# A change to a kernel

A Trainium2 kernel in raw Bass. Each change is traced through the code before it is run; then its result is given, and at the end why.

## The inputs

From the reference program:

~~~python
kernel_name = 'mk_gnn_preln_d4_gnn_r8_08bdc2'
~~~

The reference program's inputs, by name, type and shape:

~~~text
x: float32 [12500, 128]
src: int32 [212500]
dst: int32 [212500]
edge_attr_16: float32 [212500, 16]
L0_gnn_W1: float32 [128, 128]
L0_gnn_a_src1: float32 [4, 32]
L0_gnn_a_dst1: float32 [4, 32]
L0_gnn_b1: float32 [128]
L0_gnn_W2: float32 [128, 128]
L0_gnn_a_src2: float32 [1, 128]
L0_gnn_a_dst2: float32 [1, 128]
L0_gnn_b2: float32 [128]
L1_gnn_eW1: float32 [272, 128]
L1_gnn_eb1: float32 [128]
L1_gnn_eW2: float32 [128, 128]
L1_gnn_eb2: float32 [128]
L1_gnn_nW1: float32 [256, 128]
L1_gnn_nb1: float32 [128]
L1_gnn_nW2: float32 [128, 128]
L1_gnn_nb2: float32 [128]
L2_gnn_W1: float32 [128, 128]
L2_gnn_b1: float32 [128]
L2_gnn_g1: float32 [128]
L2_gnn_be1: float32 [128]
L2_gnn_W2: float32 [128, 128]
L2_gnn_b2: float32 [128]
L2_gnn_g2: float32 [128]
L2_gnn_be2: float32 [128]
L2_gnn_Wf: float32 [128, 128]
L2_gnn_bf: float32 [128]
L3_gnn_gamma: float32 [128]
L3_gnn_beta: float32 [128]
L3_gnn_W_self: float32 [128, 128]
L3_gnn_W_neigh: float32 [128, 128]
L3_gnn_b: float32 [128]
~~~

## The kernel

This version passes the check below. Parts that the changes do not touch are left out, as marked.

~~~python
from contextlib import ExitStack
import concourse.bass as bass
from concourse import mybir
F32 = mybir.dt.float32
I32 = mybir.dt.int32
BF16 = mybir.dt.bfloat16
ALU = mybir.AluOpType
ACT = mybir.ActivationFunctionType
AX_X = mybir.AxisListType.X
P = 128
N = 12500
E = 212500
D = 128
NT = (N + P - 1) // P
NP = NT * P
WIN = NP + P
ROW = 1664
G = ROW // P
K = G * P
EP = K * P
LAST = E - (P - 1) * ROW
GRP = 7
GW = GRP * P
NG = NT // GRP
HALF = 8
EI = K // (2 * HALF)
KE = (E + P - 1) // P
BT = 32
NBT = K // BT
# ... lines 30 to 35 stand in the diff
BW = P
NB = NP // BW
RW = D + 4
RQ = 4
KT = 1764
LR = 8
NT_B = (KT + P - 1) // P
NQ = KT // RQ
RB = K // HALF
FILL, FILL_AT_ONCE = 7, 6
class Signal:
    def __init__(self, sem, at):
        self.sem, self.at = sem, at
    def after(self, n):
        return n + self.at
    def passed(self, n):
        self.at += n
def build(nc, t, out, stop=99):
    ctx = ExitStack()
    with ctx:
        ctx.enter_context(nc.allow_non_contiguous_dma(reason="columns of one element a row, all short"))
# ... lines 57 to 59 left out
        def sig(name, lead=LEAD):
            signals.append(Signal(ctx.enter_context(nc.semaphore(name)), lead))
            return signals[-1]
# ... lines 63 to 68 left out
        ald_e = dram("ald_e", (K * HEADS, P))
# ... lines 70 to 75 left out
        base_d = dram("base_d", (NT_B * P,), I32)
        part_d = dram("part_d", (P, NP))
        dst_d = dram("dst_d", (K, P), I32)
        attr_d = dram("attr_d", (EP, 16))
        whole_rows = [dram(f"whole_rows{a}", (NP + 2 * K, D)) for a in range(2)]
        eb_i_d = dram("eb_i_d", (G, P), I32)
        piece_d = dram("piece_d", (2 * K,), I32)
# ... lines 83 to 86 left out
        same_d = dram("same_d", (P, ROW))
# ... lines 88 to 90 left out
        srcT = sb("srcT", [P, K + BT], I32)
        locT = sb("locT", [P, K])
        ebi = sb("ebi", [1, K], I32)
# ... lines 94 to 102 left out
        piece_idx = sb("piece_idx", [P, 2 * G], I32)
        bcol = sb("bcol", [P, 8])
        idx = sb("idx", [P, 2 * HALF], I32)
        first_at = sb("first_at", [P, 1], I32)
        start_i = sb("start_i", [P, NT], I32)
# ... lines 108 to 110 left out
        st6 = sb("st6", [P, 5 * P])
# ... lines 112 to 117 left out
        def hslot(n):
            return hs[:, n * ROW:(n + 1) * ROW]
        def fslot(n):
            return F[:, n * ROW:(n + 1) * ROW]
        row = lambda ap: ap.rearrange("(a n) -> a n", a=1)
# ... lines 123 to 127 left out
        summed = sig("summed")
# ... lines 129 to 134 left out
        achain = sig("achain")
        loads = sig("loads")
        loads2 = sig("loads2")
        stores = sig("stores")
        pe_a = sig("pe_a")
        pe_b = sig("pe_b")
        pe_c = sig("pe_c")
        act_a = sig("act_a")
        act_b = sig("act_b")
        act_c = sig("act_c")
        dve_a = sig("dve_a")
        dve_b = sig("dve_b")
        dve_c = sig("dve_c")
        brought = sig("brought")
        pe_t, pe_z, pe_m, pe_d = (sig(n) for n in ("pe_t", "pe_z", "pe_m", "pe_d"))
        turned_in, z2_ready, h1_ready, msg_ready, slot_ready, slot_picked, counted = (
            sig(n) for n in ("turned_in", "z2_ready", "h1_ready", "msg_ready", "slot_ready", "slot_picked", "counted"))
        pe_s = sig("pe_s")
        win_in = [sig(f"win_in{a}", 0) for a in range(LR)]
        packed, turned, loc_rows, softmax_step, exped, w_turned, w_ready, ends_kept, pieces_kept, ald_in = (
            sig(n) for n in ("packed", "turned", "loc_rows", "softmax_step", "exped", "w_turned", "w_ready", "ends_kept",
# ... lines 156 to 161 stand in the diff
                                    "row"))
        tallied, totals, begun, chained = (sig(n) for n in ("tallied", "totals", "begun", "chained"))
        p_in = [sig(f"p_in{b}") for b in range(2)]
        base_found, base_out = sig("base_found"), sig("base_out")
        loc_in, wins_in, attr_in = ([sig(f"{n}{a}", 0) for a in range(3)] for n in ("loc_in", "wins_in", "attr_in"))
        hot_ready, attr_turned, attrT_in, u_made, u_out, loc_packed, edge_clear, rec_clear, lns_in, normed_in = (
            sig(n) for n in ("hot_ready", "attr_turned", "attrT_in", "u_made", "u_out", "loc_packed", "edge_clear", "rec_clear",
                             "lns_in", "normed_in"))
        order_in = sig("order_in")
        index_in = [sig(f"index_in{n}") for n in range(2)]
        fetched = [[sig(f"fetched{n}_{m}") for m in range(4)] for n in range(2)]
        weights_in, rows_read, starts_ready, sent_back, tile_heads, ends_in_rows, own_counts = (
            sig(n) for n in ("weights_in", "rows_read", "starts_ready", "sent_back", "tile_heads", "ends_in_rows", "own_counts"))
        ex_zero, dve_p, act_c2 = (sig(n) for n in ("ex_zero", "dve_p", "act_c2"))
        spread = sig("spread", 0)
        picked = sig("picked", 0)
        half_in = [sig(f"half_in{b}", 0) for b in range(2)]
        half_out = [sig(f"half_out{b}") for b in range(2)]
        more_in = [sig(f"more_in{b}") for b in range(4)]
        def linker(eng, s=chain):
            def link(ins):
# ... lines 183 to 192 left out
        dstI, srcI = hslot(0).bitcast(I32), hslot(1).bitcast(I32)
        dstF, srcF, locF = hslot(2), hslot(3), hslot(4)
        same = hslot(6)
        used = [7 * ROW]
# ... lines 197 to 200 left out
        tally_h, tally_x, tile_idx = in_slot7(NT), in_slot7(NT), in_slot7(NT).bitcast(I32)
        heads_T, beyond = in_slot7(P).bitcast(I32), in_slot7(2)
# ... lines 203 to 206 left out
        ends_flat, piece_no, piece_to, piece_i = small(0), small(1), small(2), small(3).bitcast(I32)
# ... lines 208 to 212 left out
        rows = wk[:, 28 * P:28 * P + 2 * GRP * P].bitcast(I32)
        first_f = st6[:, P:P + G]
        first_i, lo_i, lo_f, hi_f = (st6[:, P + 16 * n:P + 16 * n + G] for n in range(1, 5))
# ... lines 216 to 218 left out
        with nc.Block() as block:
            @block.gpsimd
            def _(pool):
                nc.gpsimd.iota(st6[:, 0:P].bitcast(I32), pattern=[[1, P]], base=0, channel_multiplier=0).then_inc(brought.sem, 1)
                nc.gpsimd.iota(sm[:, 0:NT].bitcast(I32), pattern=[[P, NT]], base=0, channel_multiplier=1).then_inc(brought.sem, 1)
                nc.gpsimd.iota(piece_i, pattern=[[1, 2 * G]], base=0, channel_multiplier=2 * G).then_inc(brought.sem, 1)
            @block.sync
            def _(sp):
                sp.wait_ge(dve_b.sem, dve_b.after(4))
                srcf, dstf = t["src"], t["dst"]
                def in_rows(buf, ap, done):
                    for p0, p1 in ((0, 112), (112, 127)):
                        sp.dma_start(buf[p0:p1, :], ap[p0 * ROW:p1 * ROW].rearrange("(p j) -> p j", j=ROW)).then_inc(done.sem, 16)
                    sp.dma_start(buf[127:128, 0:LAST], flat(ap[127 * ROW:E])).then_inc(done.sem, 16)
                in_rows(dstI, dstf, loads)
                sp.dma_start(prevI[1:P, :], dstf[0:127 * ROW].rearrange("(p j) -> p j", j=ROW)[:, ROW - 1:ROW]).then_inc(loads.sem, 16)
                sp.dma_start(idx[0:P - 1, 1:2], dstf[LAST:E].rearrange("(p j) -> p j", j=ROW)[:, ROW - LAST:ROW - LAST + 1]).then_inc(loads.sem, 16)
# ... lines 236 to 240 left out
                sp.dma_start(xs[0:N - (NT - 1) * P, (NT - 1) * D:NT * D], t["x"][(NT - 1) * P:N, :]).then_inc(x_in.sem, 16)
                sp.wait_ge(loads.sem, loads.after(16 * 6))
            @block.scalar
            def _(act):
                act.wait_ge(dve_b.sem, dve_b.after(5))
                act.dma_start(first_W, t["L0_gnn_W1"]).then_inc(weights_in.sem, 16)
                for n, name in enumerate(("L0_gnn_a_src1", "L0_gnn_a_dst1")):
# ... lines 248 to 251 left out
            def _(v):
                link = linker(v)
                v.memset(dstI[96:128, LAST:], N).then_inc(dve_b.sem, 1)
                v.memset(srcI[96:128, LAST:], N).then_inc(dve_b.sem, 1)
# ... lines 256 to 259 left out
                link(v.tensor_copy(iota_row[:, :], st6[:, 0:P].bitcast(I32)))
                link(v.tensor_copy(sm[:, NT:2 * NT], sm[:, 0:NT].bitcast(I32)))
                link(v.tensor_copy(pcol[:, :], sm[:, NT:NT + 1]))
                v.tensor_scalar(bounds, iota_row[:, 0:NB], float(BW), BW - 0.5, ALU.mult, ALU.add)
                v.memset(below[:, 0:1], float(-ROW))
# ... lines 265 to 269 left out
                v.memset(F[:, 0:4 * ROW], 0.0)
# ... lines 271 to 274 left out
                link(v.tensor_copy(first_i.bitcast(I32), first_f))
                link(v.tensor_scalar(lo_i.bitcast(I32), first_i.bitcast(I32), P - 1, None, ALU.bitwise_and))
                link(v.tensor_copy(lo_f, lo_i.bitcast(I32)))
# ... lines 278 to 311 left out
        def row_stats(v, src, q):
            for j in range(GRP):
                c = q * GRP + j
                v.bn_stats(st6[:, bass.ds(c * 6, 6)], src[:, bass.ds(c * D, D)]).then_inc(dve_s.sem, 1)
        def stats_of(v, src, q):
            for j in range(GRP):
                c = q * GRP + j
                v.bn_stats(st6[:, c * 6:c * 6 + 6], src[:, c * D:(c + 1) * D]).then_inc(dve_s.sem, 1)
        def mean_and_rstd(v, act_done, stats_here=True):
            st = st6[:, 0:NT * 6].rearrange("p (i s) -> p i s", s=6)
            col = lambda n: st[:, :, n:n + 1].rearrange("p i s -> p (i s)")
# ... lines 323 to 326 left out
            v.tensor_tensor(a, col(1), col(4), ALU.add)
            v.tensor_tensor(b, col(1), col(4), ALU.subtract)
            link(v.tensor_tensor(rstd[:, :], col(2), col(5), ALU.add))
# ... lines 330 to 339 left out
        def norm_on_act(act, src, dst, q, func, done):
            for c in range(q * GRP, (q + 1) * GRP):
                last = act.activation(dst[:, c * D:(c + 1) * D], src[:, c * D:(c + 1) * D], func,
                                      scale=rstd[:, c:c + 1], bias=nmr[:, c:c + 1])
            last.then_inc(done.sem, 1)
        def layer_norm(src, dst, have_stats=False, next_stats=False, loading=()):
            on_dve = [] if next_stats else [q for q in range(NG) if q % 2]
            with nc.Block() as block:
# ... lines 348 to 354 left out
                def _(v):
                    if not have_stats:
                        with v.Fori(0, NG) as i:
                            row_stats(v, src, i)
                    mean_and_rstd(v, act_a)
                    for n, q in enumerate(on_dve):
                        sg, dg = (group(a[:, q * GW:(q + 1) * GW]) for a in (src, dst))
# ... lines 362 to 365 left out
                    if next_stats:
                        for q in range(NG):
                            v.wait_ge(act_c.sem, act_c.after(q + 1))
                            for j in range(GRP):
                                c = q * GRP + j
                                last = v.bn_stats(st6[:, c * 6:c * 6 + 6], dst[:, c * D:(c + 1) * D])
                                last.then_inc(dve_s.sem, 1)
                @block.scalar
                def _(act):
# ... lines 375 to 377 left out
                    for q in range(NG):
                        if q not in on_dve:
                            norm_on_act(act, src, dst, q, ACT.Relu, act_c)
# ... lines 381 to 392 left out
        def rows_of(table, q):
            at_q = slice(q * GW, (q + 1) * GW) if isinstance(q, int) else bass.ds(q * GW, GW)
            return table[at_q, 0:D].rearrange("(i p) f -> p i f", p=P)
        def project(weight, table, from_f=False, bias=None, scale=False, init_f=False, al=None, heads=0,
# ... lines 397 to 403 left out
            with nc.Block() as block:
# ... lines 405 to 448 left out
                if al is not None:
                    @block.gpsimd
                    def _(pool):
                        for i in range(NT):
                            n = min(P, N + 1 - i * P)
                            if i % GRP == 0:
                                pool.wait_ge(dve_b.sem, dve_b.after(i // GRP + 1))
                            pool.indirect_dma_start(ex, bass.IndirectOffsetOnAxis(start_i[0:n, i:i + 1], 0),
# ... lines 457 to 508 left out
                def _(sp):
# ... lines 510 to 515 left out
                    for q in range(NG):
# ... lines 517 to 519 left out
                        if al is not None:
                            sp.dma_start(table[q * GW:(q + 1) * GW, :].rearrange("(i p) f -> p i f", p=P), in_rows(q % 2))\
                                .then_inc(half_out[q % 2].sem, 16)
                        else:
                            sp.dma_start(rows_of(table, q), group(ost[q % 2])).then_inc(half_out[q % 2].sem, 16)
# ... lines 525 to 549 left out
        QUAD = 4
# ... lines 551 to 558 left out
        def first_nodes(k0):
            return nc.values_load_multi_w_load_instructions(
                ebi[0:1, k0:k0 + HALF], engines=[mybir.EngineType.DVE], min_val=0, max_val=NP,
                skip_runtime_bounds_check_because="dst holds node numbers")[1]
# ... lines 563 to 566 left out
        index_lists = [ald[0:QUAD, n * P:(n + 1) * P].bitcast(I32) for n in range(2)]
        single_rows = [st6[:, 0:QUAD * P], wk[:, 34 * P:38 * P]]
        def fetch_rows(eng, engine, table, quads, n, between=None):
            for m, g in enumerate(quads):
                if m > 0:
                    eng.wait_ge(summed.sem, summed.after(quads[m - 1] + 1))
                eng.dma_start(index_lists[n], t["src"][g * QUAD * P:(g + 1) * QUAD * P].rearrange("(u e) -> u e", e=P))\
                    .then_inc(index_in[n].sem, 16)
                eng.wait_ge(index_in[n].sem, index_in[n].after(16 * (m + 1)))
                for u in range(QUAD):
                    for e0 in range(0, P, HALF):
                        at_row = nc.values_load_multi_w_load_instructions(
                            index_lists[n][u:u + 1, e0:e0 + HALF], engines=[engine], min_val=0, max_val=N,
                            skip_runtime_bounds_check_because="src holds node numbers")[1]
                        for e in range(HALF):
                            eng.dma_start(single_rows[n][e0 + e:e0 + e + 1, u * P:(u + 1) * P], table[bass.ds(at_row[e], 1), 0:D])\
# ... lines 583 to 585 left out
        def aggregate(table, loading=(), pe_beside=None, dve_beside=None, act_program=None, last_load=None):
            NH, NQD, NBK, W4 = K // HALF, K // QUAD, 6, QUAD * P
            tiles_of = lambda g: min(QUAD, KE - g * QUAD)
            singles = [BY_SP, () if act_program is not None else BY_ACT]
            gathers_in = lambda g: 0 if any(g in quads for quads in singles) else tiles_of(g)
            gathered_upto = lambda g: 16 * sum(gathers_in(h) for h in range(g % 4, g + 1, 4))
            zeros = wk[0:1, 4 * HALF * P:4 * HALF * P + W4 // 2].bitcast(BF16)
            with nc.Block() as block:
                @block.sync
                def _(sp):
                    for dst, src in loading:
                        sp.dma_start(dst, src).then_inc(loads.sem, 16)
                    fetch_rows(sp, mybir.EngineType.SP, table, singles[0], 0, last_load)
# ... lines 599 to 601 left out
                def _(pool):
                    for g in range(NQD):
                        if g % 2 == 0 and g >= 4:
                            pool.wait_ge(summed.sem, summed.after(g - 2))
                        for u in range(gathers_in(g)):
                            k = g * QUAD + u
                            pool.indirect_dma_start(gbuf[g % 4 * QUAD + u], None, table, bass.IndirectOffsetOnAxis(srcT[:, edges_of(k)], 0))\
                                .then_inc(gathered[g % 4].sem, 16)
                @block.tensor
                def _(pe):
                    for g in range(NQD):
                        if g % 2 == 0:
                            ahead = nc.values_load_multi_w_load_instructions(
                                ebi[0:1, g * QUAD:(g + 2) * QUAD], engines=[mybir.EngineType.PE], min_val=0, max_val=3 * P,
                                skip_runtime_bounds_check_because="dst holds every node in order")[1]
# ... lines 617 to 624 left out
                        for n, quads in enumerate(singles):
                            if g in quads:
                                m = quads.index(g)
# ... lines 628 to 631 left out
                        for u in range(tiles_of(g)):
                            j = (g * QUAD + u) % (2 * HALF)
                            at = g % NBK * W4
                            to = PS[:, at:at + P] if u == 0 else PS[:, bass.ds(ahead[g % 2 * QUAD + u] + at, P)]
                            last = pe.matmul(to, rows[u], onehot[j], start=False, stop=u == tiles_of(g) - 1, skip_group_check=True)
                        last.then_inc(summed.sem, 1)
# ... lines 638 to 641 left out
                else:
                    @block.scalar
                    def _(act):
                        fetch_rows(act, mybir.EngineType.Activation, table, singles[1], 1)
                @block.vector
                def _(v):
                    def make(h):
                        if h >= 2:
                            v.wait_ge(summed.sem, summed.after(2 * h - 2))
# ... lines 651 to 656 left out
                    for g in range(NQD):
                        if g % 8 == 0:
                            starts = nc.values_load_multi_w_load_instructions(
                                ebi[0:1, g * QUAD:(g + 8) * QUAD:QUAD], engines=[mybir.EngineType.DVE], min_val=0, max_val=NP,
                                skip_runtime_bounds_check_because="dst holds node numbers")[1]
                        cols = F[:, bass.ds(starts[g % 8], W4)]
                        v.wait_ge(summed.sem, summed.after(g + 1))
# ... lines 664 to 670 left out
            for a, s in enumerate(gathered[0:4]):
                s.passed(16 * sum(gathers_in(g) for g in range(a, NQD, 4)))
            for n, quads in enumerate(singles):
                index_in[n].passed(16 * len(quads))
                for m in range(len(quads)):
                    fetched[n][m].passed(16 * QUAD * P)
            summed.passed(NQD)
# ... lines 678 to 680 left out
        def attention(heads, table, ald_table, ex, whole_rows, next_columns=None, fills=None, sums_from=None):
            R = heads * BT
            TW = D + heads
            HALF_ROW = ROW // 2
            held = [F[:, h * ROW:(h + 1) * ROW] for h in range(heads)]
            same = F[:, ROW * HEADS:ROW * (HEADS + 1)]
            raw = [F[:, ROW * (HEADS + 1):ROW * (HEADS + 1) + HALF_ROW * heads], wk[:, P:P + HALF_ROW * heads]]
            alh = wk[:, 0:heads]
            gt = [hs[:, s * BT * TW:(s + 1) * BT * TW].rearrange("p (j f) -> p j f", f=TW) for s in range(2)]
# ... lines 690 to 695 left out
            pack_al, pack_loc, loc_r, ald_r, z, t1, p_r, w_r, same_r = (in_wk(P) for _ in range(9))
            md, cut_r, w_c, ends = in_wk(2 * P), in_wk(P + 1), in_wk(P), in_wk(NBT * 4)
            m_r, d_r = md[:, 0:P], md[:, P:2 * P]
            heads_of = lambda a: a[:, 0:R].rearrange("p (h j) -> p h j", j=BT)
            w_psum = lambda s: bank(6 + s, P)
            def gather(pool, n, j):
                pool.indirect_dma_start(gt[n % 2][:, j, :], None, table,
                                        bass.IndirectOffsetOnAxis(srcT[:, n * BT + j:n * BT + j + 1], 0)).then_inc(half_in[n % 2].sem, 16)
            with nc.Block() as block:
                @block.gpsimd
                def _(pool):
                    pool.indirect_dma_start(alh, None, ald_table,
                                            bass.IndirectOffsetOnAxis(first_at[:, 0:1], 0)).then_inc(picked.sem, 16)
                    for j in range(BT):
                        gather(pool, 0, j)
                @block.scalar
                def _(act):
                    for m in range(2):
                        act.dma_start(raw[m], ex.rearrange("(p m j) h -> m p (j h)", p=P, m=2)[m]).then_inc(ald_in.sem, 16)
                @block.sync
                def _(sp):
                    sp.dma_start(same, same_d).then_inc(loads2.sem, 16)
                    rows = ald_e[0:K * heads, :].rearrange("(g u h j) c -> u h j g c", u=P // BT, h=heads, j=BT)
                    for h in range(heads):
                        sp.wait_ge(dve_a.sem, dve_a.after(h + 1))
                        for u in range(P // BT):
                            sp.dma_start(rows[u, h], held[h][u * BT:(u + 1) * BT, :].rearrange("j (g c) -> j g c", c=P))\
                                .then_inc(stores.sem, 16)
                    sp.wait_ge(stores.sem, stores.after(16 * heads * (P // BT)))
                @block.vector
                def _(v):
                    v.wait_ge(loads2.sem, loads2.after(16))
                    v.wait_ge(picked.sem, picked.after(16))
                    v.wait_ge(ald_in.sem, ald_in.after(32))
# ... lines 730 to 734 left out
                            ins = v.tensor_tensor_scan(held[h][:, at], same[:, at], ad, start, ALU.mult, ALU.add)
                            if m == 0:
                                ins.then_inc(dve_b.sem, 1)
                                v.wait_ge(dve_b.sem, dve_b.after(h + 1))
                            else:
                                ins.then_inc(dve_a.sem, 1)
            loads2.passed(16)
            picked.passed(16)
            ald_in.passed(32)
            dve_a.passed(heads)
            dve_b.passed(heads)
            stores.passed(16 * heads * (P // BT))
            MASKS, SUMMED_AL, LOGITS, MAX, SHIFTED, SUM, WEIGHTS, STEPS = 2, 3, 4, 6, 7, 9, 11, 11
            QH = BT // HALF
            QB = BT // QUAD
            RING = 3
            NATTR = 50
            ATTR = E // NATTR
            FILLS = KT // (FILL * FILL_AT_ONCE)
            ZW = 396
# ... lines 755 to 763 stand in the diff
                            act.wait_ge(turned.sem, turned.after(n * 2))
                        act.copy(heads_of(pack_loc), locT[:, n * BT:(n + 1) * BT].unsqueeze(1).broadcast_to([P, heads, BT]))\
                            .then_inc(packed.sem, 1)
                        act.wait_ge(turned.sem, turned.after(n * 2 + 1))
# ... lines 768 to 776 stand in the diff
                                 md[0:R, :].rearrange("p (w c) -> p w c", c=P)[:, :, 0:P:P - 1]).then_inc(ends_kept.sem, 1)
                        for g in range(n * QB, (n + 1) * QB):
                            act.wait_ge(summed.sem, summed.after(g + 1))
                            act.copy(kept.rearrange("p (e k) -> p k e", e=2)[:, g * QUAD:(g + 1) * QUAD, :],
                                     in_bank(g).rearrange("p (j c) -> p j c", c=P)[:, :, 0:P:P - 1]).then_inc(pieces_kept.sem, 1)
                @block.gpsimd
                def _(pool):
                    for n in range(1, NBT):
                        for h in range(QH):
# ... lines 786 to 798 stand in the diff
                                         t["edge_attr_16"][rows, :].rearrange("(a b) d -> a (b d)", a=10)).then_inc(loads.sem, 16)
                        if fills is not None and n == 0:
                            sp.wait_ge(dve_a.sem, dve_a.after(1))
                            sp.dma_start(fills[0][0:WIN, :].rearrange("(p i) d -> p (i d)", p=P).rearrange("p (m c) -> p m c", c=ZW),
                                         blank.unsqueeze(1).broadcast_to([P, 32, ZW])).then_inc(late_zero.sem, 16)
                        if fills is not None and 1 <= n <= FILLS:
# ... lines 805 to 810 stand in the diff
                    if heads > 1:
                        sp.wait_ge(loads.sem, loads.after(16 * NATTR))
                @block.tensor
                def _(pe):
                    for n in range(NBT):
                        s = n % 2
                        pe.wait_ge(packed.sem, packed.after(2 * n + 1))
                        if n > 0:
                            pe.wait_ge(loc_rows.sem, loc_rows.after(n))
                        pe.transpose(bank(4, P)[0:R, :], pack_loc[:, 0:R], ident[:, :]).then_inc(turned.sem, 1)
                        pe.wait_ge(packed.sem, packed.after(2 * n + 2))
                        if n > 0:
                            pe.wait_ge(softmax_step.sem, softmax_step.after((n - 1) * STEPS + SUMMED_AL))
                        pe.transpose(bank(5, P)[0:R, :], pack_al[:, 0:R], ident[:, :]).then_inc(turned.sem, 1)
                        pe.wait_ge(softmax_step.sem, softmax_step.after(n * STEPS + WEIGHTS))
                        if n > 0:
                            pe.wait_ge(scaled.sem, scaled.after(n * QH - 1))
                        pe.transpose(w_psum(s), w_r, ident[:, :]).then_inc(w_turned.sem, 1)
                        for g in range(n * QB, (n + 1) * QB):
                            if g >= RING:
                                pe.wait_ge(added.sem, added.after((g - RING + 1) * QUAD))
# ... lines 832 to 835 left out
                            for u in range(QUAD):
                                j = g % QB * QUAD + u
                                last = pe.matmul(tile_of(in_bank(g), u), gt[s][:, j, 0:D], onehot[j % (2 * HALF)], start=True, stop=True)
                            last.then_inc(summed.sem, 1)
                @block.vector
                def _(v):
                    v.memset(same_r[0:R, 0:1], 0.0)
# ... lines 843 to 847 left out
                    v.memset(cut_r[0:R, 0:1], -BIG)
                    v.memset(cut_r[0:R, P:P + 1], -BIG)
# ... lines 850 to 854 left out
                    for n in range(NBT):
                        s = n % 2
                        def onehots(h):
                            q = n * QH + h
                            if q >= 2:
                                v.wait_ge(summed.sem, summed.after(2 * q - 2))
# ... lines 861 to 864 left out
                        def scale(h):
                            g4 = gt[s][:, h * HALF:(h + 1) * HALF, 0:D].rearrange("p j (h d) -> p j h d", h=heads)
                            w4 = w_psum(s)[:, 0:R].rearrange("p (h j) -> p j h", j=BT)[:, h * HALF:(h + 1) * HALF, :]
                            v.tensor_tensor(g4, g4, w4.unsqueeze(3).broadcast_to([P, HALF, heads, D // heads]), ALU.mult)\
                                .then_inc(scaled.sem, 1)
                        def add(h):
                            k0 = n * BT + h * HALF
                            first_dst = first_nodes(k0)
                            for j in range(HALF):
                                k = k0 + j
                                cols = F[:, bass.ds(first_dst[j] + 1, P - 2)]
# ... lines 876 to 882 left out
                        def step(ins):
                            steps[0] += 1
                            ins.then_inc(softmax_step.sem, 1)
                            v.wait_ge(softmax_step.sem, softmax_step.after(n * STEPS + steps[0]))
                        v.wait_ge(loc_rows.sem, loc_rows.after(n + 1))
                        step(v.tensor_tensor(same_r[0:R, 1:], loc_r[0:R, 1:], loc_r[0:R, :-1], ALU.is_equal))
                        step(v.tensor_scalar(cut_r[0:R, 1:P], same_r[0:R, 1:], -1.0, BIG, ALU.add, ALU.mult))
                        onehots(0)
                        v.wait_ge(turned.sem, turned.after(2 * n + 2))
                        v.wait_ge(ald_in.sem, ald_in.after((n + 1) * 16))
                        step(v.tensor_tensor(z[0:R, :], bank(5, P)[0:R, :], ald_r[0:R, :], ALU.add))
                        step(v.scalar_tensor_tensor(z[0:R, :], z[0:R, :], SLOPE, z[0:R, :], ALU.mult, ALU.max))
                        step(v.tensor_tensor_scan(t1[0:R, :], cut_r[0:R, 0:P], z[0:R, :], -BIG, ALU.add, ALU.max))
                        if n > 0:
                            v.wait_ge(ends_kept.sem, ends_kept.after(n))
                        step(v.tensor_tensor_scan(m_r[0:R, ::-1], cut_r[0:R, 1:][:, ::-1], t1[0:R, ::-1], -BIG, ALU.add, ALU.max))
                        step(v.tensor_tensor(p_r[0:R, :], z[0:R, :], m_r[0:R, :], ALU.subtract))
                        onehots(1)
                        v.wait_ge(exped.sem, exped.after(n + 1))
                        step(v.tensor_tensor_scan(t1[0:R, :], same_r[0:R, :], p_r[0:R, :], 0.0, ALU.mult, ALU.add))
                        step(v.tensor_tensor_scan(d_r[0:R, ::-1], cut_r[0:R, 1:][:, ::-1], t1[0:R, ::-1], -BIG, ALU.add, ALU.max))
                        step(v.reciprocal(t1[0:R, :], d_r[0:R, :]))
                        if n > 0:
                            v.wait_ge(w_turned.sem, w_turned.after(n))
                        step(v.tensor_tensor(w_r[0:R, :], p_r[0:R, :], t1[0:R, :], ALU.mult))
                        v.wait_ge(w_turned.sem, w_turned.after(n + 1))
                        scale(0)
                        scale(1)
                        for h in range(2, QH):
                            add(h - 2)
                            onehots(h)
# ... lines 914 to 919 stand in the diff
            for one in (loc_rows, exped, ends_kept, w_turned):
                one.passed(NBT)
            summed.passed(NBT * QB)
            pieces_kept.passed(NBT * QB)
            ald_in.passed(16 * NBT)
            if heads > 1:
                loads.passed(16 * NATTR)
            if fills is not None:
                dve_a.passed(1)
                late_zero.passed(16 * (1 + FILLS))
            onehot_ready.passed(NBT * QH)
# ... lines 931 to 937 stand in the diff
            pieces, runs, sums = in_wk(heads * WD), in_wk(heads * WD), in_wk(heads * WD)
            t1, cut, cut_next, carry, crow = (in_wk(w) for w in (WD, WD, WD, 4 * HEADS, 3 * P))
            crow = crow[0:HEADS, :]
            zh = [pieces[:, h * WD:(h + 1) * WD] for h in range(heads)]
            runh = [runs[:, h * WD:(h + 1) * WD] for h in range(heads)]
            in_tiles = lambda a: a.rearrange("p (h g e) -> p h g e", g=G, e=2)
            alone = same_ends[:, :].rearrange("p (g e) -> p g e", e=2)[:, :, 1]
            spread_c = in_wk(2 * K)
            coef = spread_c.rearrange("p (g e c) -> p g e c", e=2, c=P)
            run = spread_c
            weighed, keep_b = hs[:, 0:2 * K], hs[:, 2 * K:4 * K]
            piece_rows = weighed.rearrange("p (m f) -> p m f", f=D)
            whole = [hs[:, 2 * K + b * GW:2 * K + (b + 1) * GW] for b in range(2)]
            with nc.Block() as block:
                def ends_in(eng, u0):
                    for u in range(u0, P // BT, 2):
                        for h in range(heads):
                            eng.dma_start(sq[u * BT:(u + 1) * BT, h * NBT:(h + 1) * NBT].rearrange("j (g w) -> j g w", w=4),
                                          ends[h * BT:(h + 1) * BT, :].rearrange("j (g u w) -> j g u w", u=P // BT, w=4)[:, :, u])\
                                .then_inc(loads.sem, 16)
                @block.sync
                def _(sp):
                    ends_in(sp, 0)
                    sp.dma_start(keep_b, row(keep_d).broadcast_to([P, 2 * K])).then_inc(loads2.sem, 16)
                    sp.wait_ge(loads.sem, loads.after(16 * heads * (P // BT)))
                @block.scalar
                def _(act):
                    ends_in(act, 1)
                    if next_columns is not None:
                        for dst, src in next_columns[0]:
                            act.dma_start(dst, src).then_inc(more_in[0].sem, 16)
                @block.vector
                def _(v):
# ... lines 971 to 974 left out
                    v.wait_ge(loads.sem, loads.after(16 * heads * (P // BT)))
                    for h in range(heads):
                        of_w = sq[:, h * NBT:(h + 1) * NBT].rearrange("p (g w e) -> p g w e", w=2, e=2)
# ... lines 978 to 981 left out
            loads.passed(16 * heads * (P // BT))
# ... lines 983 to 1004 left out
            def segment_total(kind):
                hold, op0, op1, none = {"max": (cut, ALU.add, ALU.max, -BIG), "sum": (same_ends[:, :], ALU.mult, ALU.add, 0.0)}[kind]
# ... lines 1007 to 1058 left out
            segment_total("sum")
            with nc.Block() as block:
# ... lines 1061 to 1106 left out
                def _(pool):
                    for n in range(2 * G):
                        pool.wait_ge(dve_c.sem, dve_c.after(2 * G + n + 1))
                        pool.indirect_dma_start(whole_rows, bass.IndirectOffsetOnAxis(piece_idx[:, n:n + 1], 0),
# ... lines 1111 to 1157 left out
        with nc.Block() as block:
            @block.gpsimd
            def _(pool):
                for c in range(NT):
                    if c % GRP == 0 and c >= 2 * GRP:
                        pool.wait_ge(rows_read.sem, rows_read.after(c // GRP - 1))
                    pool.indirect_dma_start(rows[:, c % (2 * GRP) * P:(c % (2 * GRP) + 1) * P], None, dst_d,
                                            bass.IndirectOffsetOnAxis(tile_idx[:, c:c + 1], 0)).then_inc(half_in[c // GRP % 2].sem, 16)
                pool.wait_ge(starts_ready.sem, starts_ready.after(1))
                pool.wait_ge(ex_zero.sem, ex_zero.after(32))
                for i in range(NT):
                    n = min(P, N + 1 - i * P)
                    if i % GRP == 0:
                        pool.wait_ge(dve_b.sem, dve_b.after(i // GRP + 1))
                    pool.indirect_dma_start(ex4, bass.IndirectOffsetOnAxis(start_i[0:n, i:i + 1], 0),
# ... lines 1173 to 1211 left out
            def _(act):
                act.dma_start(ex4.rearrange("(p j) h -> p (j h)", p=P), F[:, 0:ROW * HEADS]).then_inc(ex_zero.sem, 16)
                act.dma_start(ex1.rearrange("(p j) h -> p (j h)", p=P), F[:, 0:ROW]).then_inc(ex_zero.sem, 16)
                act.dma_start(attr_d[E:EP, :].rearrange("(a b) d -> a (b d)", a=4), F[0:4, 0:(EP - E) * 4]).then_inc(tables_zero.sem, 16)
# ... lines 1216 to 1247 left out
            def _(v):
                link = linker(v)
                def gathered_rows(q):
                    v.wait_ge(half_in[q % 2].sem, half_in[q % 2].after((q // 2 + 1) * (16 * GRP)))
# ... lines 1252 to 1255 left out
                def stats(c0, c1):
                    for c in range(c0, c1):
                        v.bn_stats(st6[:, c * 6:c * 6 + 6], xs[:, c * D:(c + 1) * D]).then_inc(dve_s.sem, 1)
# ... lines 1259 to 1285 left out
                st = st6[:, 0:NT * 6].rearrange("p (i s) -> p i s", s=6)
                col = lambda n: st[:, :, n:n + 1].rearrange("p i s -> p (i s)")
                sum_m, gap = sm[:, 0:NT], sm[:, 2 * NT:3 * NT]
                v.tensor_tensor(sum_m, col(1), col(4), ALU.add)
                v.tensor_tensor(gap, col(1), col(4), ALU.subtract)
                link(v.tensor_tensor(rstd[:, :], col(2), col(5), ALU.add))
# ... lines 1292 to 1311 left out
                v.tensor_tensor(link_next[:, :], dstF[:, ROW - 1:ROW], beyond[:, 1:2], ALU.is_equal)
# ... lines 1313 to 1354 left out
                for n, b in enumerate(own):
# ... lines 1356 to 1361 left out
                v.tensor_scalar(below[:, 1 + ON_ACT:], below[:, 1 + ON_ACT:], 2.0, -float(ROW), ALU.mult, ALU.add)
# ... lines 1363 to 1408 left out
        for s in half_in:
# ... lines 1410 to 1440 left out
        slot_i = [from_wk_end(HALF, I32) for _ in range(RING3)]
# ... lines 1442 to 1448 left out
        full_i = in_hs(NB, I32)
        pm8, p_i = in_hs(1), in_hs(2, I32)
# ... lines 1451 to 1478 left out
        loc_i, spare, base_f, base_i = in_F(P, I32), in_F(NB), in_F(NT_B), in_F(NT_B, I32)
# ... lines 1480 to 1484 left out
        rows_used = lambda n: min(HALF, (E - n * HALF // P * P + ROW - 1) // ROW - n * HALF % P)
        sent = lambda n: 16 * sum(rows_used(m) for m in range(n % RING3, n, RING3))
# ... lines 1487 to 1495 left out
        with nc.Block() as block:
            @block.sync
            def _(sp):
# ... lines 1499 to 1507 left out
                def first_rows(n):
                    return nc.values_load_multi_w_load_instructions(
                        ebi[0:1, n * HALF:(n + 1) * HALF], engines=[mybir.EngineType.SP], min_val=0, max_val=NP,
                        skip_runtime_bounds_check_because="dst holds node numbers")[1]
                def bring_windows(n, first=None):
                    r = n % RING3
                    first = first_rows(n) if first is None else first
                    for j in range(HALF):
                        sp.dma_start(tile_of(b_win[r], j), tab_b[bass.ds(first[j], P), :]).then_inc(wins_in[r].sem, 16)
                for q in range(SHARED):
                    bring_shared(q)
                for dst, src in ((W[0], t["L1_gnn_eW1"][0:D, :]), (W[1], t["L1_gnn_eW1"][D:2 * D, :]), (W[2], t["L1_gnn_eW2"]),
                                 (W[3], t["L1_gnn_nW1"][0:D, :]), (bcol[:, 0:1], colv(t["L1_gnn_nb1"])),
                                 (eb1, row(t["L1_gnn_eb1"]).broadcast_to([P, D])),
                                 (bias_b[0], row(t["L1_gnn_nb2"]).broadcast_to([P, D])),
                                 (bias_b[1], row(t["L1_gnn_eb2"]).broadcast_to([P, D])), (locT[:, :], loc_d)):
                    sp.dma_start(dst, src).then_inc(loads.sem, 16)
# ... lines 1525 to 1626 left out
            def _(v):
# ... lines 1628 to 1649 left out
                def select(n, h):
# ... lines 1651 to 1655 left out
                    v.tensor_reduce(slot_f[:, h * QUAD:(h + 1) * QUAD], chosen[h].rearrange("p (j c) -> p j c", c=NB), AX_X, ALU.add)\
                        .then_inc(packed.sem, 1)
                def number(n):
# ... lines 1659 to 1661 left out
                    v.wait_ge(packed.sem, packed.after(2 * n + 2))
# ... lines 1663 to 1718 left out
                st = st6[:, 0:NT * 6].rearrange("p (i s) -> p i s", s=6)
                col = lambda n: st[:, :, n:n + 1].rearrange("p i s -> p (i s)")
                sum_m, gap = sm[:, 0:NT], sm[:, 2 * NT:3 * NT]
                v.wait_ge(dve_s.sem, dve_s.after(NT))
                v.tensor_tensor(sum_m, col(1), col(4), ALU.add)
                v.tensor_tensor(gap, col(1), col(4), ALU.subtract)
                link(v.tensor_tensor(rstd[:, :], col(2), col(5), ALU.add))
# ... lines 1726 to 1866 left out
            def _(pool):
# ... lines 1868 to 1870 left out
                for n in range(RB):
# ... lines 1872 to 1876 left out
                    for j in range(rows_used(n)):
                        pool.indirect_dma_start(rec_d, bass.IndirectOffsetOnAxis(slot_i[r][:, j:j + 1], 0),
# ... lines 1879 to 1887 left out
        for s in (pe_z, pe_m, slot_picked, packed, u_made, u_out, loc_packed):
# ... lines 1889 to 1912 left out
        bases = wk[0:1, 6 * RQ * P:6 * RQ * P + KT].bitcast(I32)
        in_rows = lambda s: u_rows[s].rearrange("e (u w) -> e u w", w=RW)
        starts = ebi[0:1, :].rearrange("a (g u) -> a g u", u=QUAD)
        at_base = lambda n, eng: nc.values_load_multi_w_load_instructions(
            bases[0:1, bass.ds(n * RQ, RQ)], engines=[eng], min_val=0, max_val=NP - P,
            skip_runtime_bounds_check_because="the table holds first nodes of buckets")[1]
        with nc.Block() as block:
            @block.sync
            def _(sp):
# ... lines 1922 to 1931 left out
                def windows_in(n, s):
                    first = at_base(n, mybir.EngineType.SP)
                    for u in range(RQ):
                        sp.dma_start(tile_of(a_win[s], u), tab[bass.ds(first[u], P), :]).then_inc(win_in[s].sem, 16)
# ... lines 1936 to 1961 left out
            def _(v):
                def step(n, s, h):
# ... lines 1964 to 1969 left out
                    if inside(n, -FAR):
# ... lines 1971 to 1974 left out
                        first = at_base(n - FAR, mybir.EngineType.DVE)
                        v.wait_ge(pe_s.sem, pe_s.after(n - FAR + 1))
                        for u in range(RQ):
                            cols = F[:, bass.ds(first[u], BW)]
# ... lines 1979 to 2102 left out
        def batch_norm(weight=None):
            half = GW // 2
            tail = N - (2 * NG - 1) * half
# ... lines 2106 to 2156 left out
        with nc.Block() as block:
# ... lines 2158 to 2169 left out
            def _(v):
# ... lines 2171 to 2174 left out
                for n, q in enumerate(on_dve):
# ... lines 2176 to 2181 left out
            def _(sp):
                for q in range(NG):
                    if q in on_dve:
                        sp.wait_ge(dve_c.sem, dve_c.after(on_dve.index(q) + 1))
# ... lines 2186 to 2199 left out
        def turn_own_rows(pe, g):
            c = own_step(g, 8)
            if c is not None:
                pe.wait_ge(dve_c.sem, dve_c.after(c))
                for u, i in enumerate(tiles_in(c)):
# ... lines 2205 to 2214 left out
        def bring_dinv(sp):
            sp.wait_ge(dve_c.sem, dve_c.after(NCH))
            sp.dma_start(dinv_b, row(dinv_d).broadcast_to([P, NP])).then_inc(more_in[0].sem, 16)
            sp.wait_ge(more_in[0].sem, more_in[0].after(16))
        columns = lambda n: [(bcol[:, m:m + 1], colv(t["L2_gnn_" + name + n])) for m, name in enumerate(("b", "g", "be"))]
# ... lines 2220 to 2232 left out
        aggregate(tab, loading=columns("2") + [(W[0], t["L2_gnn_Wf"]), (bias_b[0], row(t["L2_gnn_bf"]).broadcast_to([P, D]))],
# ... lines 2234 to 2264 left out
        with nc.Block() as block:
# ... lines 2266 to 2277 left out
            def _(v):
                mean_and_rstd(v, act_a)
                for q in range(NG):
                    v.wait_ge(act_c.sem, act_c.after(q + 1))
                    for j in range(GRP):
                        c = q * GRP + j
                        v.bn_stats(st6[:, c * 6:c * 6 + 6], hs[:, c * D:(c + 1) * D]).then_inc(dve_c.sem, 1)
        dve_s.passed(NT); dve_b.passed(2); dve_c.passed(NT); act_a.passed(1); act_c.passed(NG)
        with nc.Block() as block:
# ... lines 2287 to 2296 left out
            def _(v):
                mean_and_rstd(v, act_a, stats_here=False)
                for n, q in enumerate(on_dve):
# ... lines 2300 to 2305 left out
            def _(sp):
                for q in range(NG):
                    if q in on_dve:
                        sp.wait_ge(dve_c.sem, dve_c.after(on_dve.index(q) + 1))
# ... lines 2310 to 2323 left out
        def own_rows_pe(pe, g):
# ... lines 2325 to 2330 left out
            if c is not None:
                pe.wait_ge(dve_a.sem, dve_a.after(NG + c))
                for u, i in enumerate(tiles_in(c)):
# ... lines 2334 to 2336 left out
            if c is not None:
                pe.wait_ge(dve_b.sem, dve_b.after(3))
                pe.wait_ge(act_a.sem, act_a.after(c + 1))
                for u, i in enumerate(tiles_in(c)):
# ... lines 2341 to 2367 left out
        aggregate(tab, loading=[(W[0], t["L3_gnn_W_self"]), (W[1], t["L3_gnn_W_neigh"]),
                                (bias_b[0], row(t["L3_gnn_b"]).broadcast_to([P, D])),
# ... lines 2370 to 2373 left out
        with nc.Block() as block:
# ... lines 2375 to 2392 left out
            def _(sp):
# ... lines 2394 to 2400 left out
                sp.dma_start(out[(NT - 1) * P:N, :], xs[0:N - (NT - 1) * P, (NT - 1) * P:]).then_inc(stores.sem, 16)
                sp.wait_ge(stores.sem, stores.after(16 * (NG + 1)))
_FIELDS = ["x", "src", "dst", "edge_attr_16",
# ... lines 2404 to 2408 left out
def kernel(**inputs):
# ... lines 2410 to 2418 left out
    out = nc.dram_tensor("out_0_dram", (N, D), F32, kind="ExternalOutput").ap()
# ... lines 2420 to 2422 left out
~~~

## The check

Each version is built for the chip and then run in the instruction-level simulator with its race detector on. The run must end, and the outputs must be finite and agree with the reference within bounds. A version can fail by a data race, a semaphore race, a deadlock, NaN or inf, wrong values, a read of memory that it has not written, or a refusal by the build. The simulator fills memory that was never written with NaN and refuses most reads of bytes that still belong to an earlier tile.

## Change 1, to the kernel above

~~~diff
--- before.py
+++ after.py
@@ -30,6 +30,7 @@
 HEADS = 4
 HID = 32
 SLOPE = 0.2
+ROWS_AT_ONCE = 32
 BIG = 1e30
 EPS = 1e-5
 LEAD = 64
@@ -156,6 +157,8 @@
                              "pieces_kept", "ald_in"))
         scattered = [sig(f"scattered{a}", 0) for a in range(4)]
         idx_taken = sig("idx_taken")
+        tile_put = sig("tile_put")
+        tile_in = [sig(f"tile_in{b}", 0) for b in range(2)]
         row_in = [sig(f"row_in{a}", 0) for a in range(LR)]
         p_z, p_max, p_add, p_exp, p_stats, p_root, p_norm_a, p_norm_d, p_turned, p_copied, p_product, p_row = (
             sig(f"p_{n}") for n in ("z", "max", "add", "exp", "stats", "root", "norm_a", "norm_d", "turned", "copied", "product",
@@ -755,9 +758,18 @@
             empty, blank = wk[:, 6 * GW - FILL * RW:], wk[:, 6 * GW - FILL * RW - ZW:6 * GW - FILL * RW]
             iota_g = PS[:, 3 * 512:3 * 512 + P]
             in_bank = lambda g: bank(g % RING)
+            first_edge = lambda col: col % P * ROW + col // P * P
+            BY_ROWS = [n for n in range(3, NBT - 2, 2) if first_edge(n * BT + BT - 1) + P <= E]
+            by_rows = lambda n, j: n in BY_ROWS and j == BT - 1
+            gathered_in = lambda n: min(BT, KE - n * BT) - (n in BY_ROWS)
+            row_list = st6[0:1, 0:P].bitcast(I32)
+            own_tile = st6[:, P:P + TW]
             with nc.Block() as block:
                 @block.scalar
                 def _(act):
+                    def bring_ald(n):
+                        act.dma_start(ald_r[0:R, :], ald_e[n * R:(n + 1) * R, :]).then_inc(ald_in.sem, 16)
+                    bring_ald(0)
                     for n in range(NBT):
                         s = n % 2
                         if n > 0:
@@ -768,9 +780,13 @@
                         if n > 0:
                             act.wait_ge(softmax_step.sem, softmax_step.after((n - 1) * STEPS + MASKS))
                         act.copy(loc_r[0:R, :], bank(4, P)[0:R, :]).then_inc(loc_rows.sem, 1)
-                        act.wait_ge(half_in[s].sem, half_in[s].after(n // 2 * (16 * BT) + 16 * min(BT, KE - n * BT)))
+                        act.wait_ge(half_in[s].sem, half_in[s].after(16 * sum(gathered_in(m) for m in range(s, n + 1, 2))))
+                        if n in BY_ROWS:
+                            act.wait_ge(tile_put.sem, tile_put.after(16 * (BY_ROWS.index(n) + 1)))
                         act.copy(heads_of(pack_al), gt[s][:, :, D:].rearrange("p j h -> p h j")).then_inc(packed.sem, 1)
                         act.wait_ge(softmax_step.sem, softmax_step.after(n * STEPS + SHIFTED))
+                        if n + 1 < NBT:
+                            bring_ald(n + 1)
                         act.activation(p_r[0:R, :], p_r[0:R, :], ACT.Exp).then_inc(exped.sem, 1)
                         act.wait_ge(softmax_step.sem, softmax_step.after(n * STEPS + SUM))
                         act.copy(ends[0:R, n * 4:n * 4 + 4].rearrange("p (w e) -> p w e", e=2),
@@ -786,13 +802,26 @@
                             if n >= 2:
                                 pool.wait_ge(summed.sem, summed.after((n - 2) * QB + 2 * h + 2))
                             for j in range(h * HALF, min((h + 1) * HALF, KE - n * BT)):
-                                gather(pool, n, j)
+                                if not by_rows(n, j):
+                                    gather(pool, n, j)
                 @block.sync
                 def _(sp):
+                    def fetch_tile(n):
+                        m = BY_ROWS.index(n)
+                        edges = first_edge(n * BT + BT - 1)
+                        sp.wait_ge(packed.sem, packed.after(2 * (n - 2) + 2))
+                        sp.dma_start(row_list, row(t["src"][edges:edges + P])).then_inc(index_in[0].sem, 16)
+                        sp.wait_ge(index_in[0].sem, index_in[0].after(16 * (m + 1)))
+                        for e0 in range(0, P, ROWS_AT_ONCE):
+                            at_row = nc.values_load_multi_w_load_instructions(
+                                row_list[:, e0:e0 + ROWS_AT_ONCE], engines=[mybir.EngineType.SP], min_val=0, max_val=N,
+                                skip_runtime_bounds_check_because="src holds node numbers")[1]
+                            for e in range(ROWS_AT_ONCE):
+                                sp.dma_start(own_tile[e0 + e:e0 + e + 1, :], table[bass.ds(at_row[e], 1), :]).then_inc(tile_in[m % 2].sem, 16)
+                        sp.wait_ge(tile_in[m % 2].sem, tile_in[m % 2].after(16 * P * (m // 2 + 1)))
+                        sp.wait_ge(summed.sem, summed.after((n - 1) * QB))
+                        sp.dma_start(gt[n % 2][:, BT - 1, :], own_tile).then_inc(tile_put.sem, 16)
                     for n in range(NBT):
-                        if n > 0:
-                            sp.wait_ge(softmax_step.sem, softmax_step.after((n - 1) * STEPS + SUMMED_AL))
-                        sp.dma_start(ald_r[0:R, :], ald_e[n * R:(n + 1) * R, :]).then_inc(ald_in.sem, 16)
                         if heads > 1 and n < NATTR:
                             rows = slice(n * ATTR, (n + 1) * ATTR)
                             sp.dma_start(attr_d[rows, :].rearrange("(a b) d -> a (b d)", a=10),
@@ -805,6 +834,8 @@
                             some = slice((n - 1) * FILL_AT_ONCE, n * FILL_AT_ONCE)
                             sp.dma_start(fills[1].rearrange("(p m j) w -> p m (j w)", p=P, j=FILL)[:, some],
                                          empty.unsqueeze(1).broadcast_to([P, FILL_AT_ONCE, FILL * RW])).then_inc(late_zero.sem, 16)
+                        if n in BY_ROWS:
+                            fetch_tile(n)
                     if fills is not None:
                         sp.wait_ge(late_zero.sem, late_zero.after(16 * (1 + FILLS)))
                     sp.wait_ge(ald_in.sem, ald_in.after(16 * NBT))
@@ -914,6 +945,10 @@
                             scale(h)
                         add(QH - 2)
                         add(QH - 1)
+            index_in[0].passed(16 * len(BY_ROWS))
+            tile_put.passed(16 * len(BY_ROWS))
+            for b, one in enumerate(tile_in):
+                one.passed(16 * P * len(BY_ROWS[b::2]))
             packed.passed(2 * NBT)
             turned.passed(2 * NBT)
             softmax_step.passed(STEPS * NBT)
@@ -931,7 +966,7 @@
             scaled.passed(NBT * QH)
             added.passed(K)
             for b, one in enumerate(half_in):
-                one.passed(16 * sum(min(BT, KE - n * BT) for n in range(b, NBT, 2)))
+                one.passed(16 * sum(gathered_in(n) for n in range(b, NBT, 2)))
             WD = 2 * G
             used = [0]
             sq = in_wk(heads * NBT)
~~~

### Trace

1. The hunks in order.
 - `ROWS_AT_ONCE = 32` is a new constant.
 - New semaphores are `tile_put` (lead 64) and `tile_in[0..1]` (lead 0).
 - `first_edge`, `BY_ROWS`, `by_rows`, `gathered_in`, `row_list` (st6 partition 0, columns 0 to 127) and `own_tile` (st6 columns 128 on, width `TW`) are added. `bring_ald` on the scalar queue issues block 0.
 - The `half_in` wait becomes a sum, a `tile_put` wait joins it, and `bring_ald(n + 1)` follows the SHIFTED wait.
 - The gpsimd loop skips j = 31 of some blocks. `fetch_tile` is added on sync, and the sync load of `ald_r` goes together with its SUMMED_AL wait.
 - `fetch_tile(n)` is called at the end of the sync trip.
 - `passed` is added for `index_in[0]`, `tile_put` and `tile_in`, and `half_in` is passed by `gathered_in`.

2. Constants: NT = 98, NP = 12544, K = 1664, KE = 1661, NBT = 52, QB = 8. `range(3, 50, 2)` gives 24 odd blocks. Column n*32+31 lies on row 127 when n%4 == 3. There first_edge = 211328 + (n//4)*128, and the test `+ P <= E` fails for n = 39 (212608 > 212500), 43 and 47. `BY_ROWS` has 21 entries, all odd, so all use `gt[1]`.

3. Is `first_edge` the order of `srcT` columns? The lines that build `srcT` are left out. `held[h]` has edge p*ROW + c at partition p. Its store `"(g u h j) c -> u h j g c"` puts tile g, row u*32+j, into block n = 4g+u at place j, so the column is g*128 + p. `eb_i_d` is (G, P), and `rows_used` counts rows with `E - n * HALF // P * P`, the same order. So column col begins at edge (col%128)*1664 + (col//128)*128, which is `first_edge`. KE cutting the last block to 29 columns fits this order less well, since the empty tiles are 1407, 1535 and 1663. That cut is retained with the same value, and no `BY_ROWS` block is near it (the last is 49). The new fetch therefore brings the rows the gather would have brought.

4. Counts of `half_in`. Block 1: 32, so 512. Block 3: 32 + 31 = 63, so 1008. Block 51 adds 29. The gpsimd loop issues 31 gathers in block 3 and 32 in block 39, matching `gathered_in`. The 32 gathers of block 0 come from the preceding block on `half_in[0]`, which is not passed in between, and the sum over m = 0, 2, … includes them. The final `passed` uses the same function.

5. Move of `ald_r`. The DVE reads it in the third step of block n (SUMMED_AL = 3). The scalar engine issues `bring_ald(n + 1)` after SHIFTED = 7, so that read is over. DVE waits `ald_in.after((n + 1) * 16)` before reading, and load n+1 cannot be issued before that wait has passed, so one load is in flight at a time. Could another load's increments fill the count? No, because of that chain. Total loads: 1 + 51 = 52, the number sync finally waits for. `ald_e` was stored with a wait on `stores` in the previous block.

6. The removed sync wait paced `attr_d` and the fills. Do they need it? The attribute copies are DRAM to DRAM into distinct rows, counted by `loads`. The fills read `blank` and `empty` only after `dve_a.after(1)` at n = 0, and later trips follow it on the same queue. Their destinations are disjoint slices. Nothing there needed the SUMMED_AL wait.

7. `fetch_tile(3)`, m = 0: it waits packed 4, the `pack_al` copy of block 1. The list load brings `index_in[0]` to 16, and the wait is for 16. Four groups of 32 rows follow, each row [1, TW] from `table[..., :]`, whose full row is also what the gather brings. The wait on `tile_in[0]` is 16*128 = 2048, the whole sum of 128 DMAs, so no intermediate count is relied upon. Then summed 16 means blocks 0 and 1 are multiplied. The copy goes to `gt[1][:, 31, :]`. Readers of that place in block 1 were the `pack_al` copy (packed 4) and the last matmul (summed 16); the DVE `scale` writes precede the matmul. The overwrite is ordered.

8. Middle trip n = 41, m = 18: the preceding entry is 37. packed 80 covers block 39, hence block 37, where the scalar engine waited `tile_put` for m = 17. So `own_tile` is no longer being read when its rows are rewritten. Last trip n = 49, m = 20: packed 96 and `tile_in[0]` 2048*11 = 22528. `passed` gives 11 entries and 10 entries for the two, and 16*21 for `tile_put` and `index_in[0]`. All agree.

9. Does the consumer see the new column? The scalar engine waits `tile_put.after(16 * (m + 1))` before the `pack_al` copy. That copy increments `packed`, PE transposes, DVE waits `turned`, and only later does `scale` touch j = 31 and PE multiply it. The chain holds. Gathers on gpsimd write other j.

10. Deadlock? SP at n needs packed of n-2 and summed of n-2. The scalar engine in block n-2 needs only an earlier `tile_put`. In block n it needs `tile_put` of n, which depends on PE through n-2. gpsimd needs summed of n-2. Every wait points backwards, so no cycle forms.

11. `row_list` reuse: SP reads the values into registers before it issues the row DMAs, and the next list load comes behind a full `tile_in` wait on the same sequencer. `tile_in` sharing alternates, but each user waits for completion first.

12. Space: st6 is 640 wide; 128 + 132 = 260 fits. Is st6 live in `attention`? Printed attention lines never use it; printed users are the statistics and `single_rows`, in other blocks. Lines 690 to 695, among others, are left out, so that is not settled wholly. All 128 rows of `own_tile` are written before the copy reads them.

13. Can 32 loaded values live at once on SP? Other loads take at most 8. The Trainium skill does not state a register count, and nothing printed refuses it. This stays an open risk of refusal by the build. Semaphores grow by three.

14. Weighing: no fault was found in order, counts or addresses. The riskiest new access is the DMA into `gt[n % 2][:, BT - 1, :]`, closed by `sp.wait_ge(summed.sem, summed.after((n - 1) * QB))` before it and the `tile_put` wait behind it. The forecast is a pass, with the 32 registers and hidden uses of st6 as the remaining doubt.

Verdict before the run: it passes the check (chance of passing: 75 in 100).

### Result

The version passed the check.

## Why change 1 passed

A near version failed with a semaphore race:

~~~text
SemaphoreRace: SP (I-9888) increments semaphore 236:half_in1 from 1792 to 1808 and is not ordered after Pool (I-4300)'s wait for it >= 1792, which can be met by Pool (I-4147) (incremented it to 1312), Pool (I-4150) (incremented it to 1328), Pool (I-4153) (incremented it to 1344), Pool (I-4156) (incremented it to 1360), Pool (I-4159) (incremented it to 1376), Pool (I-4162) (incremented it to 1392), Pool (I-4165) (incremented it to 1408), Pool (I-4168) (incremented it to 1424), Pool (I-4172) (incremented it to 1440), Pool (I-4175) (incremented it to 1456), Pool (I-4178) (incremented it to 1472), Pool (I-4181) (incremented it to 1488), Pool (I-4184) (incremented it to 1504), Pool (I-4187) (incr [cut]
~~~

From that version to this one (the hunks that bear on the fault; 2 others are left out):

~~~diff
--- before.py
+++ after.py
@@ -761,4 +762,5 @@
             BY_ROWS = [n for n in range(3, NBT - 2, 2) if first_edge(n * BT + BT - 1) + P <= E]
             by_rows = lambda n, j: n in BY_ROWS and j == BT - 1
+            gathered_in = lambda n: min(BT, KE - n * BT) - (n in BY_ROWS)
             row_list = st6[0:1, 0:P].bitcast(I32)
             own_tile = st6[:, P:P + TW]
@@ -779,5 +781,7 @@
                             act.wait_ge(softmax_step.sem, softmax_step.after((n - 1) * STEPS + MASKS))
                         act.copy(loc_r[0:R, :], bank(4, P)[0:R, :]).then_inc(loc_rows.sem, 1)
-                        act.wait_ge(half_in[s].sem, half_in[s].after(n // 2 * (16 * BT) + 16 * min(BT, KE - n * BT)))
+                        act.wait_ge(half_in[s].sem, half_in[s].after(16 * sum(gathered_in(m) for m in range(s, n + 1, 2))))
+                        if n in BY_ROWS:
+                            act.wait_ge(tile_put.sem, tile_put.after(16 * (BY_ROWS.index(n) + 1)))
                         act.copy(heads_of(pack_al), gt[s][:, :, D:].rearrange("p j h -> p h j")).then_inc(packed.sem, 1)
                         act.wait_ge(softmax_step.sem, softmax_step.after(n * STEPS + SHIFTED))
@@ -817,5 +821,5 @@
                         sp.wait_ge(tile_in[m % 2].sem, tile_in[m % 2].after(16 * P * (m // 2 + 1)))
                         sp.wait_ge(summed.sem, summed.after((n - 1) * QB))
-                        sp.dma_start(gt[n % 2][:, BT - 1, :], own_tile).then_inc(half_in[n % 2].sem, 16)
+                        sp.dma_start(gt[n % 2][:, BT - 1, :], own_tile).then_inc(tile_put.sem, 16)
                     for n in range(NBT):
                         if heads > 1 and n < NATTR:
@@ -943,4 +947,5 @@
                         add(QH - 1)
             index_in[0].passed(16 * len(BY_ROWS))
+            tile_put.passed(16 * len(BY_ROWS))
             for b, one in enumerate(tile_in):
                 one.passed(16 * P * len(BY_ROWS[b::2]))
~~~

The place most likely to break was `gt[1][:, 31, :]`, now filled by an SP copy while Pool fills the other 31 columns. The copy counts on its own semaphore: `sp.dma_start(gt[n % 2][:, BT - 1, :], own_tile).then_inc(tile_put.sem, 16)`. The scalar engine waits for `tile_put` and for a `half_in` sum from `gathered_in`, which leaves the column out.

The near version put that increment on `half_in[1]`. `half_in` starts at 0, and the opening gathers bring 49 × 16 = 784. Block 1 adds 512, giving 1296, and Pool's 31 gathers of block 3 give 1792, the value in the message. SP's copy then makes 1808.

Pool waited for 1792 at I-4300. SP's waits in `fetch_tile` order it after `packed`, `tile_in` and `summed`, and none orders it after that Pool wait or after the block 3 increments that the wait counted. No printed Pool line waits on `half_in`. The rule behind the message: an increment that a wait on the same semaphore did not count, but that could help meet it in place of one that it counted, is a race when it is ordered neither after that wait nor after the increments that the wait counted. In the passing version SP never increments `half_in`, so Pool alone counts there.

On a chip. No chip run of this version is shown, and a pass in the simulator leaves that open.

The trace in hindsight. The forecast was right. Steps 4, 7 and 9 decided it: counts per producer, order of the overwrite, and the consumer's `tile_put` wait. No step asked why the column needs a semaphore apart from `half_in`, which the near version shows to matter.

Step 12 is false in "printed users are the statistics and `single_rows`": `first_f`, `first_i`, `lo_i` and the iota row also use `st6`. Step 7 is false in "Readers of that place in block 1 were the `pack_al` copy (packed 4) and the last matmul": `scale` reads it too, and that read precedes the matmul.

Step 3's edge order rests on left-out lines. The pass settles, for this build and simulator run, the 32-value load of step 13 and the hidden `st6` uses.

To carry over. When one column of a gathered buffer is moved to another DMA queue, check whether its increment lands on the semaphore that the gathers raise, where a wait that does not count it can race with it; if so, give it a semaphore of its own, as `tile_put` here, and recount every wait and `passed` total per producer.
